# A change to a kernel

A Trainium2 kernel in raw Bass. Each change is traced through the code before it is run; then its result is given, and at the end why.

## The inputs

The reference program's inputs, by name, type and shape:

~~~text
x: float32 [8, 256, 512]
ctx_2048: float32 [8, 256, 512]
g_xattn: float32 [1]
g_ffn: float32 [1]
L0_xattn_time_decay: float32 [512]
L0_xattn_time_first: float32 [512]
L0_ffn_Wg: float32 [512, 4]
L0_ffn_bg: float32 [4]
L0_ffn_W1: float32 [4, 512, 2048]
L0_ffn_W2: float32 [4, 2048, 512]
~~~

## The kernel

This version passes the check below. Parts that the changes do not touch are left out, as marked.

~~~python
from contextlib import ExitStack
import math
import numpy as np
import concourse.bass as bass
from concourse import mybir
P = 128
BATCH, SEQ, D = 8, 256, 512
N = BATCH * SEQ
E, H, TOPK = 4, 2048, 2
CAP = N // E
TT = N // P
CT = D // P
HT = H // P
ST = CAP // P
SPT = SEQ // P
GROUPS = (1, 2, 2, 2, 1)
NG = len(GROUPS)
FIRST = tuple(SPT * sum(GROUPS[:g]) for g in range(NG + 1))
UNITS = NG * CT
UN = 2 * SEQ
RING = 8
SHIFT = 7.5
DIGIT = 3
LANES = 1 << DIGIT
ROUNDS = 10
Q = P // (E * LANES)
HB = 4
WARM = 12
FAR = 10000.0
EPS = 1e-5
START = 4
U_LEAST = -62.0
H_LESS = 512.0
ALU = mybir.AluOpType
ACT = mybir.ActivationFunctionType
AX = mybir.AxisListType
# ... lines 37 to 41 left out
RMAX = bass.bass_isa.ReduceOp.max
C_ID, C_TRI, C_GRP, C_IOTA, C_TOK, C_RESET, C_ONE, C_LANE = 0, 128, 256, 384, 512, 528, 656, 664
C_ALL = C_LANE + ROUNDS
S_TD, S_GATE, S_WG, S_BG = 0, 2 * CT, 2 * CT + 2, 2 * CT + 2 + CT * E
S_ALL = S_BG + E
def shift(r):
    return DIGIT * (ROUNDS - 1 - r)
def tiles_of(g):
    return range(FIRST[g], FIRST[g + 1])
def runs(a, b):
    cuts = [a] + [t for t in range(a + 1, b) if t % RING == 0] + [b]
    return list(zip(cuts[:-1], cuts[1:]))
def group_of(tile):
    return max(g for g in range(NG) if FIRST[g] <= tile)
STATS = {0: (2, 3), 1: (4, 5), 2: (6, 7), 3: (8, 9), 4: (10, 11), 5: (12, 13), 8: (14,), 9: (15,)}
EDGE1 = (0, 2, 4, 6, 10, 14, 16)
SCALES1 = {0: 1, 1: 2, 3: 3, 5: 4, 9: 5}
ROWS_IN = {0: (2, 3), 1: (4, 5), 3: (6,), 4: (7,), 5: (8, 9), 6: (10,), 7: (11,), 8: (12,), 9: (13,),
# ... lines 60 to 62 left out
SUMS = (10, 11, 14, 15)
EDGE2 = (0, 2, 6, 10, 13, 16)
COPY_AT = CT * (NG - 1)
def rows_out(step):
    g = step // CT - 1
    if g < 0:
        return []
    k = step % CT
    tiles = tiles_of(g)
    return [tiles[k]] if k < len(tiles) else []
def constant_table():
    t = np.zeros((P, C_ALL), np.float32)
    t[:, C_ID:C_ID + P] = np.eye(P)
    t[:, C_TRI:C_TRI + P] = np.triu(np.ones((P, P)), 1)
    t[:, C_GRP:C_GRP + P] = np.kron(np.ones((Q, Q)), np.kron(np.eye(E), np.ones((LANES, LANES))))
    t[:, C_ONE:C_ONE + LANES] = np.tile(np.eye(LANES), (P // LANES, 1))
    t[:, C_IOTA:C_IOTA + P] = np.arange(P)
    t[:, C_TOK:C_TOK + TT] = np.arange(TT)[None] * P + np.arange(P)[:, None]
    t[:, C_RESET:C_RESET + 2 * E * TT] = (np.arange(2 * E * TT) % TT != 0)
    lane = np.arange(P, dtype=np.int32)[:, None] % LANES
    t[:, C_LANE:] = np.concatenate([lane << shift(r) for r in range(ROUNDS)], 1).astype(np.int32).view(np.float32)
    return t
def program(nc, x, ctx_in, w1, w2, scalars, consts, out):
    xn2_table = nc.dram_tensor("xn2_table", (N, D), F32, kind="Internal").ap()
# ... lines 87 to 94 left out
    with stack:
        def sb(name, shape, dt=F32):
            return stack.enter_context(nc.sbuf_tensor(name, shape, dt))
        def sem(name):
            return stack.enter_context(nc.semaphore(name))
# ... lines 100 to 104 left out
        ident = cst[:, C_ID:C_ID + P]
# ... lines 106 to 119 left out
        def part(home, at, dims, dt=F32):
            cols = math.prod(dims)
            words = cols * (2 if dt in (F16, BF16) else 4) // 4
            v = home[:, at[0]:at[0] + words]
            at[0] += words
            v = v if dt == F32 else v.bitcast(dt)
            if len(dims) == 2:
                return v.rearrange("p (a b) -> p a b", a=dims[0])
            if len(dims) == 3:
                return v.rearrange("p (a b c) -> p a b c", a=dims[0], b=dims[1])
            return v
# ... lines 131 to 137 left out
        w1_hi = part(early, at, (CT, H), F16)
        w1_lo = part(early, at, (CT, H), F16)
# ... lines 140 to 165 left out
        tok = part(arena, at, (ST, D))
        tok_hi = part(arena, at, (CT, CAP), F16)
        tok_lo = part(arena, at, (CT, CAP), F16)
# ... lines 169 to 172 left out
        hot = part(arena, at, (TT, P), F16)
# ... lines 174 to 203 left out
        flags = sb("flags", [P, 2, E, TT], BF16)
# ... lines 205 to 209 left out
        put = sb("put", [P, E, TT, ST * 4], F16)
# ... lines 211 to 224 left out
        ps = stack.enter_context(nc.psum_tensor("ps", [P, 8, 512], F32))
        PX, PL = 4, 7
        PR = [5, 6] * (TT // 2 - 1) + [3, 0]
        PC, PW, PF, PG, PI = 7, 4, 5, 6, 4
        PT_L = 1
        PH, PY, PT, PT0 = [0, 1, 6, 7], [2, 3], [4, 5], [2, 3, 4, 5]
# ... lines 231 to 302 left out
        b_taken = sem("list_taken")
        c_tok = [sem(f"tokens_landed_{k}") for k in range(ST)]
        c_tokt = sem("tokens_transposed")
        c_tokhi = sem("token_hi_ready")
        c_toklo = sem("token_lo_ready")
        c_wtop = sem("weight_top_ready")
        c_w1sum = sem("w1_magnitudes_summed")
        c_hsc = sem("h_scale_steps")
        c_wall = sem("weight_top_shared")
        c_topt = sem("weight_top_transposed")
        c_first = sem("all_reduce_loaded")
        c_w2sum = sem("w2_magnitudes_summed")
        c_wpow = sem("weight_power_ready")
        c_wpow2 = sem("weight_power_bounded")
        c_wpow3 = sem("weight_power_inverted")
        c_down = sem("weight_scale_ready")
        c_w1hi = sem("w1_hi_ready")
        c_w1lo = sem("w1_lo_ready")
        c_w2hi = sem("w2_hi_ready")
        c_w2lo = sem("w2_lo_ready")
        c_h = sem("h_in_psum")
        c_gelu = sem("gelu_ready")
        c_hhi = sem("h_hi_ready")
        c_hlo = sem("h_lo_ready")
        c_y = sem("y_in_psum")
        c_yscs = sem("yscale_steps")
        c_yout = sem("y_rows_ready")
        c_add = [sem("rows_added_0"), sem("rows_added_1")]
        def start(eng, *sems):
            for x in sems:
                eng.sem_inc(x, START)
        passed = {name: sem(f"passed_{name}") for name in ("pe", "act", "pool", "dve")}
        def hold(eng, name):
            eng.sem_inc(passed[name], 1)
        def pair(u, first, last):
            both = ps[:, 2 * (u % 2):2 * (u % 2) + 2, :].rearrange("p b s -> p (b s)")
            return both[:, first:last]
        def piece_of(t):
            return t if t < SPT else t // 2 + 1 if t < FIRST[2] else FIRST[2] // 2 + group_of(t) - 1
        def length(u):
            return GROUPS[u // CT] * SEQ
        def starts(ap, u):
            return ap.rearrange("p (b s) -> p b s", s=SEQ)[:, :, 0:1]
        block = stack.enter_context(nc.Block())
        @block.sync
        def _(sp):
            def rows_of(v, first, last):
                return v[:, first:last, :]
            for t in range(SPT):
                sp.dma_start(x_sb[:, t:t + 1, :], rows_of(x_v, t, t + 1)).then_inc(s_x[piece_of(t)], 16)
            sp.dma_start(cst[:, 0:C_TRI], consts[:, 0:C_TRI]).then_inc(s_id, 16)
            sp.wait_ge(s_x[piece_of(SPT - 1)], 16)
            for t in range(FIRST[1], FIRST[2], 2):
                sp.dma_start(x_sb[:, t:t + 2, :], rows_of(x_v, t, t + 2)).then_inc(s_x[piece_of(t)], 16)
            a, b = FIRST[1], FIRST[2]
            sp.dma_start(c_sb[:, a:b, :], rows_of(c_v, a, b)).then_inc(s_c[1], 16)
            sp.dma_start(cst[:, C_TRI:], consts[:, C_TRI:]).then_inc(s_cst, 16)
            a, b = FIRST[2], FIRST[3]
            sp.dma_start(x_sb[:, a:b, :], rows_of(x_v, a, b)).then_inc(s_x[piece_of(a)], 16)
            sp.dma_start(c_sb[:, a:RING, :], rows_of(c_v, a, RING)).then_inc(s_c[2], 16)
            for g in range(3, NG):
                a, b = FIRST[g], FIRST[g + 1]
                sp.dma_start(x_sb[:, a:b, :], rows_of(x_v, a, b)).then_inc(s_x[piece_of(a)], 16)
            start(sp, s_w1, s_w2)
            sp.wait_ge(s_m, FIRST[3] - RING)
            sp.dma_start(c_sb[:, 0:FIRST[3] - RING, :], rows_of(c_v, RING, FIRST[3])).then_inc(s_c[3], 16)
            sp.wait_ge(s_m, FIRST[4] - RING)
# ... lines 370 to 373 left out
            def store_x1(g):
                a, b = FIRST[g], FIRST[g + 1]
                sp.wait_ge(s_x1, b)
                sp.dma_start(out_v[:, a:b, :], x_sb[:, a:b, :]).then_inc(s_x1st[g], 16)
            def store_xn2(g):
                a, b = FIRST[g], FIRST[g + 1]
                sp.wait_ge(s_xn2, b)
                for i, j in runs(a, b):
                    sp.dma_start(xn2_v[:, i:j, :], xn2[:, i % RING:i % RING + j - i, :]).then_inc(s_xn2st[g], 16)
            def first_w2(k, groups):
                for g in groups:
                    sp.wait_ge(s_x1st[g], 16)
                a, b = k * HT // CT, (k + 1) * HT // CT
                sp.dma_start(w2_raw[:, a:b, :], w2_v[:, 0, a:b, :]).then_inc(s_w2q[k], 16)
            for g in range(NG - 2):
# ... lines 389 to 397 left out
            first_w2(3, (4,))
            with sp.Fori(1, E) as e:
                sp.wait_ge(c_w1hi, START + e * CT)
                sp.wait_ge(c_w1lo, START + e * CT)
                sp.dma_start(w1_raw[:, :, :], w1_v[:, bass.ds(e, 1)].rearrange("p a k h -> p (a k) h")).then_inc(s_w1, 16)
                sp.wait_ge(c_w2hi, START + e * HT)
                sp.wait_ge(c_w2lo, START + e * HT)
                sp.dma_start(w2_raw[:, :, :], w2_v[:, bass.ds(e, 1)].rearrange("p a t d -> p (a t) d")).then_inc(s_w2, 16)
        @block.tensor
        def _(pe):
            start(pe, b_prefix, c_tokt, c_h, c_y)
            def kv(u):
                g, ct = u // CT, u % CT
                if u >= 2:
                    pe.wait_ge(s_den if GROUPS[g] > 1 else s_num, u - 1)
                for i, t in enumerate(tiles_of(g)):
                    if ct == 0:
# ... lines 415 to 418 left out
                for i, t in enumerate(tiles_of(g)):
                    if ct == 0:
                        pe.wait_ge(s_m, t + 1)
                    last = nc.tensor.transpose(pair(u, i * P, (i + 1) * P), mv[:, t % RING, ct * P:(ct + 1) * P], ident)
                last.then_inc(s_kv, 1)
            def xt(u):
                g, ct = u // CT, u % CT
                if u >= 1:
                    pe.wait_ge(s_x1t, u)
                for i, t in enumerate(tiles_of(g)):
                    last = nc.tensor.transpose(ps[:, PX, i * P:(i + 1) * P], x_sb[:, t, ct * P:(ct + 1) * P], ident)
                last.then_inc(s_xt, 1)
            def residual_rows(t):
                g = group_of(t)
                part_t = slice((t - FIRST[g]) * P, (t - FIRST[g] + 1) * P)
                pe.wait_ge(s_x1t, CT * (g + 1))
                if 2 <= t < FIRST[NG - 1]:
                    pe.wait_ge(s_x1, t - 1)
                for k in range(CT):
                    last = nc.tensor.transpose(ps[:, PR[t], k * P:(k + 1) * P], x1t[:, g % 2, k, part_t], ident)
                last.then_inc(s_row, 1)
            def router(u):
                g, ct, q = u // CT, u % CT, u // CT % (NG - 1)
                cols = slice(0, length(u)) if g < NG - 1 else slice(UN - length(u), UN)
                pe.wait_ge(s_x1t, u + 1)
                if u == 0:
                    pe.wait_ge(setup_d, 6)
                if u == COPY_AT:
                    pe.wait_ge(s_ltc, 1)
                nc.tensor.matmul(ps[32 * q:32 * q + E, PL, cols], wg_c[:, ct, :], x1t[:, g % 2, ct, 0:length(u)],
                                 start=ct == 0, stop=ct == CT - 1).then_inc(s_lgu, 1)
            def router_rows(part):
                pe.wait_ge(s_ltc, part + 1)
                for b in (2 * part, 2 * part + 1):
                    last = nc.tensor.transpose(ps[:, PT_L, b * P:(b + 1) * P], lgt[:, b * P:(b + 1) * P], ident)
                last.then_inc(s_ltt, 1)
            pe.wait_ge(s_id, 16)
            kv(0)
# ... lines 457 to 459 left out
            for k in range(CT):
                last = nc.tensor.matmul(ps[:, PL, 0:E], ones32[:, :], wg_raw[:, k, :], start=k == 0, stop=k == CT - 1)
            last.then_inc(setup_p, 1)
            for u in range(UNITS):
                if u + 2 < UNITS:
# ... lines 465 to 475 left out
            router_rows(1)
            def top_everywhere(count, m, bank):
                pe.wait_ge(c_wtop, START + count)
                nc.tensor.transpose(ps[:, bank, 0:P], wtop[:, m:m + 1].to_broadcast([P, P]), ident).then_inc(c_topt, 1)
            for i in range(TT // Q):
                if i % (TT // Q // 2) == 0:
                    pe.wait_ge(b_wide, i // (TT // Q // 2) + 1)
                last = nc.tensor.transpose(ps[:, 0, i * P:(i + 1) * P], prob_x[:, i, :], ident)
            last.then_inc(b_lanes, 1)
            for r in range(ROUNDS):
                pe.wait_ge(b_spot, r + 1)
                nc.tensor.matmul(ps[:, PC, 0:LANES], group16[:, :], spot[:, :], start=True, stop=True).then_inc(b_lane_n, 1)
                if r == 0:
                    top_everywhere(1, 0, PW)
            pe.wait_ge(b_thr, 1)
            nc.tensor.transpose(ps[:, PW, 0:P], base[:, 0:1].bitcast(F32).to_broadcast([P, P]), ident).then_inc(b_thrall, 1)
            pe.wait_ge(b_flags, START + 2)
            f = flags[:, :, :, :].rearrange("p a e t -> p (a e t)")
            nc.tensor.matmul(ps[:, PF, 0:2 * E * TT], tri16[:, :], f, start=True, stop=True).then_inc(b_prefix, 1)
            nc.tensor.matmul(ps[:, PG, 0:2 * E * TT], ones16[:, :], f, start=True, stop=True).then_inc(b_prefix, 1)
            for t in range(TT):
                if t % (TT // 2) == 0:
                    pe.wait_ge(b_hot, t // (TT // 2) + 1)
                last = nc.tensor.matmul(ps[:, PI, 0:ST * 4], hot[:, t, :], put[:, 0, t, :], start=t == 0, stop=t == TT - 1)
            last.then_inc(b_hotused, 1)
            def next_list(e):
                for t in range(TT):
                    if t % (TT // 2) == 0:
                        pe.wait_ge(b_hot, e * 2 + t // (TT // 2) + 3)
                    last = nc.tensor.matmul(ps[:, PI, 0:ST * 4], hot[:, t, :],
                                            put[:, bass.ds(e + 1, 1), t, :].rearrange("p a c -> p (a c)"),
                                            start=t == 0, stop=t == TT - 1)
                last.then_inc(b_hotused, 1)
            def tokens(done, blocks):
                for s in range(ST):
                    pe.wait_ge(c_tok[s], (done + 1) * 16)
                pe.wait_ge(b_taken, done * 2 + 2)
                for k in blocks:
                    if k >= 2:
                        pe.wait_ge(c_tokhi, START + done * CT + k - 1)
                        pe.wait_ge(c_toklo, START + done * CT + k - 1)
                    for s in range(ST):
                        last = nc.tensor.transpose(ps[:, PT[k % 2], s * P:(s + 1) * P], tok[:, s, k * P:(k + 1) * P], ident)
                    last.then_inc(c_tokt, 1)
            def keep_warm(count):
                for k in range(count):
                    nc.tensor.matmul(ps[:, PH[0], :], w1_hi[:, 0, 0:P], w1_hi[:, 0, 0:CAP], start=True, stop=True)
            def first_tokens():
                pe.wait_ge(c_w1hi, START + CT)
                keep_warm(WARM)
                pe.wait_ge(b_taken, 2)
                for s in range(ST):
                    if s > 0:
                        keep_warm(2)
                    pe.wait_ge(c_tok[s], 16)
                    for k in range(CT):
                        last = nc.tensor.transpose(ps[:, PT0[k], s * P:(s + 1) * P], tok[:, s, k * P:(k + 1) * P], ident)
                        if s == ST - 1:
                            last.then_inc(c_tokt, 1)
            def up_product(e):
                pe.wait_ge(c_w1hi, START + (e + 1) * CT)
                hold(pe, "pe")
                with pe.Fori(0, HT // HB) as g:
                    pe.wait_ge(c_w1lo, START + e * CT + g + 1)
                    for q in range(HB):
                        pe.wait_ge(c_gelu, START + e * HT + g * HB + q - HB + 1)
                        at = bass.ds((g * HB + q) * P, P)
                        n = 0
                        for k in range(CT):
                            if q == 0:
                                pe.wait_ge(c_tokhi, START + e * CT + k + 1)
                                pe.wait_ge(c_toklo, START + e * CT + k + 1)
                            for w, t in ((w1_hi, tok_hi), (w1_hi, tok_lo), (w1_lo, tok_hi)):
                                last = nc.tensor.matmul(ps[:, PH[q], :], w[:, k, at], t[:, k, :],
                                                        start=n == 0, stop=n == 3 * CT - 1)
                                n += 1
                        last.then_inc(c_h, 1)
            def down_block(e, s):
                pe.wait_ge(c_yout, START + e * ST + max(s - 1, 0))
                for t in range(HT):
                    if s == 0:
                        pe.wait_ge(c_hhi, START + e * HT + t + 1)
                        pe.wait_ge(c_hlo, START + e * HT + t + 1)
                        pe.wait_ge(c_w2hi, START + e * HT + t + 1)
                        pe.wait_ge(c_w2lo, START + e * HT + t + 1)
                    for n, (h, w) in enumerate(((h_hi, w2_hi), (h_hi, w2_lo), (h_lo, w2_hi))):
                        last = nc.tensor.matmul(ps[:, PY[s % 2], :], h[:, t, s * P:(s + 1) * P], w[:, t, :],
                                                start=t == 0 and n == 0, stop=t == HT - 1 and n == 2)
                last.then_inc(c_y, 1)
            top_everywhere(2, 1, PC)
            first_tokens()
            with pe.Fori(0, E - 1) as e:
                up_product(e)
                next_list(e)
                down_block(e, 0)
                down_block(e, 1)
                tokens(e + 1, (0, 1))
                down_block(e, 2)
                tokens(e + 1, (2, 3))
                down_block(e, 3)
            up_product(E - 1)
            for s in range(ST):
                down_block(E - 1, s)
        @block.scalar
        def _(act):
            act.dma_start(small[:, :], scalars).then_inc(s_small, 16)
            for t in range(SPT):
                act.dma_start(c_sb[:, t:t + 1, :], c_v[:, t:t + 1, :]).then_inc(s_c0[t], 16)
            nc.scalar.preload_act_table(ACT.Tanh)
            act.wait_ge(s_small, 16)
            nc.scalar.activation(tgate[:, :], gates, ACT.Tanh).then_inc(setup_a, 1)
            nc.scalar.preload_act_table_set("natural_log_exp_and_others")
            def first_scale(t):
                act.wait_ge(s_mv1, t + 1)
                nc.scalar.activation(var1[:, t:t + 1], mv1[:, t, 1:2], ACT.Ln, bias=eps[:, :]).then_inc(s_lnv, 1)
                act.wait_ge(s_lnv, t + 1)
                nc.scalar.activation(r1[:, t:t + 1], var1[:, t:t + 1], ACT.Exp, scale=-0.5).then_inc(s_r0, 1)
            def set_decay(k, part):
                act.wait_ge(s_zero, k + 1)
                v = decay[:, k, part * UN:(part + 1) * UN].rearrange("p (b s) -> p b s", s=SEQ)[:, :, 1:SEQ]
                nc.scalar.activation(v, v, ACT.Identity, bias=chan[:, 1, k:k + 1]).then_inc(s_decay, 1)
            def exp_rows(t):
                if t < SPT:
                    act.wait_ge(s_nb0, t + 1)
                    act.wait_ge(s_r0, t + 1)
                else:
                    act.wait_ge(s_nb, 2 * max(g for g in range(len(EDGE1)) if EDGE1[g] <= t))
                if t >= RING:
                    act.wait_ge(s_kv, CT * (group_of(t - RING) + 1))
                nc.scalar.activation(ek[:, t % RING, :], x_sb[:, t, :], ACT.Exp,
                                     bias=nb1[:, t:t + 1], scale=r1[:, t:t + 1]).then_inc(s_ek, 1)
# ... lines 607 to 618 left out
            for k in range(CT):
                set_decay(k, 0)
            start(act, c_tokhi, c_w1hi, c_w2hi, c_gelu, c_w2sum, c_w1sum)
            def take_rows(t):
                act.wait_ge(s_row, t + 1)
                if t >= FIRST[NG - 1]:
                    act.wait_ge(s_bn2, t - EDGE2[NG - 1] + 1)
                nc.scalar.activation(x_sb[:, t, :], ps[:, PR[t], :], ACT.Copy, accum_out=sum2[:, t:t + 1]).then_inc(s_x1, 1)
            def sum_squares(t):
                act.wait_ge(s_x1, t + 1)
                nc.scalar.activation(neg2[:, t:t + 1], sum2[:, t:t + 1], ACT.Copy, scale=-1.0 / D).then_inc(s_neg2, 1)
                act.wait_ge(s_neg2, t + 1)
                nc.scalar.activation(square[:, :], x_sb[:, t, :], ACT.Square, bias=neg2[:, t:t + 1],
                                     accum_out=sq2[:, t:t + 1]).then_inc(s_sq2, 1)
            def one_over_den(u):
                cols = slice(0, length(u))
                act.wait_ge(s_den, u + 1)
                if u >= 2:
                    act.wait_ge(s_y, u - 1)
                nc.scalar.activation(rden[:, u % 2, cols], den[:, u % 2, cols], ACT.Ln,
                                     scale=chan[:, 5, u % CT:u % CT + 1]).then_inc(s_ln, 1)
                act.wait_ge(s_ln, u + 1)
                nc.scalar.activation(rden[:, u % 2, cols], rden[:, u % 2, cols], ACT.Exp, scale=-1.0).then_inc(s_r, 1)
            def router_copy(part):
                act.wait_ge(s_lgu, COPY_AT if part == 0 else UNITS)
                some = slice(part * UN // 2, (part + 1) * UN // 2)
                nc.scalar.copy(lgt[:, some], ps[:, PL, some]).then_inc(s_ltc, 1)
            def w1_half_row(j):
                act.wait_ge(s_w1, START + 16)
                if j >= 2:
                    act.wait_ge(c_w1sum, START + j - 1)
                nc.scalar.activation(burnt[:, j % 2, :], w1_raw[:, j // 2, j % 2 * (H // 2):(j % 2 + 1) * (H // 2)], ACT.Abs,
                                     scale=1.0 / H, accum_out=wmax[:, 0, j:j + 1]).then_inc(c_w1sum, 1)
# ... lines 652 to 675 left out
            def w1_high(e):
                act.wait_ge(c_down, START + 2 * e + 1)
                for k in range(CT):
                    nc.scalar.activation(w1_hi[:, k, :], w1_raw[:, k, :], ACT.Copy, scale=down[:, 0:1]).then_inc(c_w1hi, 1)
            def w1_magnitudes(e):
                act.wait_ge(s_w1, START + (e + 1) * 16)
                act.wait_ge(c_hlo, START + e * HT)
                for k in range(CT):
                    act.wait_ge(c_w1sum, START + 2 * CT + (e - 1) * CT + max(k - 1, 0))
                    nc.scalar.activation(spent[:, k % 2, :], w1_raw[:, k, :], ACT.Abs, scale=1.0 / H,
                                         accum_out=wmax[:, 0, k:k + 1]).then_inc(c_w1sum, 1)
            def w2_magnitudes(e, parts=range(CT)):
                act.wait_ge(c_hlo, START + e * HT)
                if not isinstance(e, int) or e > 0:
                    act.wait_ge(s_w2, START + e * 16)
                for k in parts:
                    if isinstance(e, int) and e == 0:
                        act.wait_ge(s_w2q[k], 16)
                    some = w2_raw[:, k * HT // CT:(k + 1) * HT // CT, :].rearrange("p a b -> p (a b)")
                    act.wait_ge(c_w2sum, START + e * CT + max(k - 1, 0))
                    nc.scalar.activation(spent[:, k % 2, :], some, ACT.Abs, scale=1.0 / (HT * D // CT),
                                         accum_out=wmax[:, 1, k:k + 1]).then_inc(c_w2sum, 1)
            def token_high(done, blocks, bank=PT * 2):
                for k in blocks:
                    act.wait_ge(c_tokt, START + done * CT + k + 1)
                    nc.scalar.copy(tok_hi[:, k, :], ps[:, bank[k], :]).then_inc(c_tokhi, 1)
            def gelu_and_w2(e):
                act.wait_ge(c_down, START + 2 * e + 2)
                act.wait_ge(c_y, START + e * ST)
                hold(act, "act")
                with act.Fori(0, HT // HB) as g:
                    for q in range(HB):
                        at = g * HB + q
                        nc.scalar.activation(w2_hi[:, bass.ds(at, 1), :].rearrange("p a d -> p (a d)"),
                                             w2_raw[:, bass.ds(at, 1), :].rearrange("p a d -> p (a d)"),
                                             ACT.Copy, scale=down[:, 1:2]).then_inc(c_w2hi, 1)
                        act.wait_ge(c_h, START + e * HT + at + 1)
                        act.wait_ge(c_hlo, START + e * HT + g * HB + q - HB + 1)
                        nc.scalar.activation(h_f[:, q, :], ps[:, PH[q], :], ACT.Gelu,
                                             scale=up[:, 0:1]).then_inc(c_gelu, 1)
            nc.scalar.preload_act_table(ACT.Gelu)
            act.wait_ge(s_kv, UNITS)
            act.wait_ge(s_m, TT)
            w2_magnitudes(0, (0, 1))
            w1_high(0)
            w2_magnitudes(0, (2, 3))
            token_high(0, range(CT), PT0)
            with act.Fori(0, E - 1) as e:
                gelu_and_w2(e)
                act.wait_ge(c_h, START + (e + 1) * HT)
                w1_magnitudes(e + 1)
                w1_high(e + 1)
                token_high(e + 1, (0, 1))
                w2_magnitudes(e + 1)
                token_high(e + 1, (2, 3))
            gelu_and_w2(E - 1)
        @block.gpsimd
        def _(pool):
            start(pool, c_wall)
            nc.gpsimd.memset(mhalf[:, :], -0.5).then_inc(s_mhalf, 1)
            pool.wait_ge(s_mhalf, 1)
            nc.gpsimd.tensor_scalar(var2[:, :], mhalf[:, :], 1.0, None, ALU.add).then_inc(s_mhalf, 1)
            pool.wait_ge(s_mhalf, 2)
            def scales1(g):
                some = slice(EDGE1[g], EDGE1[g + 1])
                pool.wait_ge(s_mv1, EDGE1[g + 1])
                hold(pool, "pool")
                nc.gpsimd.tensor_scalar(var1[:, some], mv1[:, some, 1], EPS, None, ALU.add).then_inc(s_var1, 1)
                pool.wait_ge(s_var1, g)
                nc.gpsimd.tensor_tensor(r1[:, some], var1[:, some], mhalf[:, some], ALU.pow).then_inc(s_r1, 1)
                pool.wait_ge(s_r1, g)
                nc.gpsimd.tensor_tensor(nb1[:, some], mv1[:, some, 0], r1[:, some], ALU.mult).then_inc(s_nb, 1)
                pool.wait_ge(s_nb, 2 * g - 1)
                nc.gpsimd.tensor_scalar(nb1[:, some], nb1[:, some], -1.0, -SHIFT, ALU.mult, ALU.add).then_inc(s_nb, 1)
            def m_rows(t):
                if t < FIRST[2]:
                    pool.wait_ge(s_c[1], 16)
                elif t < RING:
                    pool.wait_ge(s_c[2], 16)
                else:
                    pool.wait_ge(s_c[group_of(t) + 1 if t >= FIRST[3] else 3], 16)
                pool.wait_ge(s_ek, t + 1)
                if t == SPT:
                    pool.wait_ge(s_m, SPT)
                hold(pool, "pool")
                nc.gpsimd.tensor_tensor(mv[:, t % RING, :], ek[:, t % RING, :], c_sb[:, t % RING, :], ALU.mult).then_inc(s_m, 1)
            def quotient(u):
                cols = slice(0, length(u))
                pool.wait_ge(s_r, u + 1)
                pool.wait_ge(s_num, u + 1)
                if u >= 2:
                    pool.wait_ge(s_x1t, u - 1)
                nc.gpsimd.tensor_tensor(y_a[:, u % 2, cols], num[:, u % 2, cols], rden[:, u % 2, cols], ALU.mult).then_inc(s_y, 1)
            def scales2(g):
                some = slice(EDGE2[g], EDGE2[g + 1])
                if g < NG - 1:
                    pool.wait_ge(s_sq2, EDGE2[g + 1])
                    hold(pool, "pool")
                    nc.gpsimd.tensor_scalar(var2[:, some], sq2[:, some], 1.0 / D, EPS, ALU.mult, ALU.add).then_inc(s_var2, 1)
                else:
                    pool.wait_ge(s_mv2, EDGE2[g + 1] - EDGE2[g])
                    hold(pool, "pool")
                    nc.gpsimd.tensor_scalar(var2[:, some], mv2[:, :, 1], EPS, None, ALU.add).then_inc(s_var2, 1)
                pool.wait_ge(s_var2, g + 1)
                nc.gpsimd.tensor_tensor(r2_all[:, some], var2[:, some], mhalf[:, some], ALU.pow).then_inc(s_r2, 1)
                if g == NG - 1:
                    nc.gpsimd.tensor_scalar(neg2[:, some], mv2[:, :, 0], -1.0, None, ALU.mult).then_inc(s_neg2, 1)
            def norm2(t):
                pool.wait_ge(s_r2, max(g for g in range(NG) if EDGE2[g] <= t) + 1)
                if t >= EDGE2[NG - 1]:
                    pool.wait_ge(s_neg2, EDGE2[NG - 1] + 1)
                if t >= RING:
                    g = group_of(t - RING)
                    pool.wait_ge(s_xn2st[g], 16 * len(runs(FIRST[g], FIRST[g + 1])))
                hold(pool, "pool")
                nc.gpsimd.tensor_scalar(xn2[:, t % RING, :], x_sb[:, t, :], neg2[:, t:t + 1], r2_all[:, t:t + 1],
                                        ALU.add, ALU.mult).then_inc(s_xn2, 1)
# ... lines 793 to 806 left out
            def share_top(count, m):
                pool.wait_ge(c_wtop, START + count)
                pool.wait_ge(c_wpow, START + count - 1)
                hold(pool, "pool")
                nc.gpsimd.partition_all_reduce(wall[:, m:m + 1], wtop[:, m:m + 1], P, RMAX).then_inc(c_wall, 1)
            def gather(e):
                pool.wait_ge(b_taken, 2 * e + 1)
                hold(pool, "pool")
                for s in range(ST):
                    nc.gpsimd.indirect_dma_start(tok[:, s, :], None, xn2_table,
                                                 bass.IndirectOffsetOnAxis(ap=idx[:, e, s:s + 1], axis=0),
                                                 bounds_check=N - 1, compute_op=ALU.bypass).then_inc(c_tok[s], 16)
            def scatter(e, tiles):
                for s in tiles:
                    pool.wait_ge(c_yout, START + e * ST + s + 1)
                    hold(pool, "pool")
                    nc.gpsimd.indirect_dma_start(out_rows, bass.IndirectOffsetOnAxis(ap=idx[:, e, s:s + 1], axis=0),
                                                 y_c[:, s % 2, :], None,
                                                 bounds_check=N - 1, compute_op=ALU.add).then_inc(c_add[s % 2], 16)
            def added(e):
                for n in range(2):
                    pool.wait_ge(c_add[n], (e + 1) * 16 * ST // 2)
# ... lines 829 to 837 left out
            for e in range(E - 1):
                pool.wait_ge(c_tokt, START + (e + 1) * CT)
                gather(e + 1)
                share_top(2 * e + 3, 0)
# ... lines 842 to 848 left out
        def _(dve):
# ... lines 850 to 852 left out
            def moments(t):
                dve.wait_ge(s_x[piece_of(t)], 16)
                nc.vector.bn_stats(bn1[:, t, :], x_sb[:, t, :]).then_inc(s_bn1, 1)
            def gather_moments(t):
                dve.wait_ge(s_bn1, t + 1)
                nc.vector.bn_aggr(mv1[:, t, :], bn1[:, t, :]).then_inc(s_mv1, 1)
            def scan(u):
                size = 2 * length(u)
                dve.wait_ge(s_kv, u + 1)
                if u < CT or u == CT:
                    dve.wait_ge(s_decay, u + 1 if u < CT else 2 * CT)
                if u >= 2:
                    dve.wait_ge(s_num, u - 1)
                nc.vector.tensor_tensor_scan(state[:, u % 2, 1:size + 1], decay[:, u % CT, 0:size], pair(u, 0, size),
                                             0.0, ALU.mult, ALU.add).then_inc(s_scan, 1)
            def set_starts(u):
                size = 2 * length(u)
                dve.wait_ge(s_scan, u + 1)
                nc.vector.tensor_copy(starts(state[:, u % 2, 0:size], u), starts(pair(u, 0, size), u)).then_inc(s_fix, 1)
            def sums(u):
                n, size, c = u % 2, length(u), chan[:, 3, u % CT:u % CT + 1]
                dve.wait_ge(s_fix, u + 1)
                if u >= 2:
                    dve.wait_ge(s_ln, u - 1)
                nc.vector.scalar_tensor_tensor(den[:, n, 0:size], state[:, n, size:2 * size], c, pair(u, size, 2 * size),
                                               ALU.mult, ALU.add).then_inc(s_den, 1)
                if u >= 2:
                    dve.wait_ge(s_y, u - 1)
                nc.vector.scalar_tensor_tensor(num[:, n, 0:size], state[:, n, 0:size], c, pair(u, 0, size),
                                               ALU.mult, ALU.add).then_inc(s_num, 1)
            def residual(u):
                g, ct, size = u // CT, u % CT, length(u)
                dve.wait_ge(s_y, u + 1)
                dve.wait_ge(s_xt, u + 1)
                if g >= 2:
                    dve.wait_ge(s_row, FIRST[g - 1])
                    dve.wait_ge(s_lgu, CT * (g - 1))
                nc.vector.scalar_tensor_tensor(x1t[:, g % 2, ct, 0:size], y_a[:, u % 2, 0:size], chan[:, 6, ct:ct + 1],
                                               ps[:, PX, 0:size], ALU.mult, ALU.add).then_inc(s_x1t, 1)
            def clear_decay(k):
                nc.vector.memset(decay[:, k, :], 0.0).then_inc(s_zero, 1)
            def first_shift(t):
                dve.wait_ge(s_neg0, t + 1)
                dve.wait_ge(s_r0, t + 1)
                nc.vector.tensor_scalar(nb1[:, t:t + 1], r1[:, t:t + 1], neg2[:, t:t + 1], -SHIFT, ALU.mult, ALU.add).then_inc(s_nb0, 1)
            def negated_mean(t):
                dve.wait_ge(s_mv1, t + 1)
                nc.vector.tensor_scalar(neg2[:, t:t + 1], mv1[:, t, 0:1], -1.0, None, ALU.mult).then_inc(s_neg0, 1)
            def first_m_rows(t):
                dve.wait_ge(s_c0[t], 16)
                dve.wait_ge(s_ek, t + 1)
                nc.vector.tensor_tensor(mv[:, t, :], ek[:, t, :], c_sb[:, t, :], ALU.mult).then_inc(s_m, 1)
# ... lines 905 to 909 left out
            dve.wait_ge(s_small, 16)
            nc.vector.tensor_scalar(chan[:, 2, :], td[:, 1, :], U_LEAST, None, ALU.max).then_inc(setup_d, 1)
            dve.wait_ge(setup_d, 3)
            nc.vector.tensor_scalar(chan[:, 4, :], chan[:, 2, :], 0.0, SHIFT, ALU.min, ALU.add).then_inc(setup_d, 1)
# ... lines 914 to 923 left out
            dve.wait_ge(setup_a, 5)
            nc.vector.tensor_scalar(chan[:, 6, :], chan[:, 5, :], tgate[:, 0:1], None, ALU.mult).then_inc(setup_d, 1)
            for u in range(UNITS):
                scan(u)
# ... lines 928 to 935 left out
                if u == 0:
# ... lines 937 to 939 left out
                    nc.vector.tensor_tensor(wg_c[:, :, :], wg_raw[:, :, :], wg_mean[:, :].unsqueeze(1).to_broadcast([P, CT, E]),
                                            ALU.subtract).then_inc(setup_d, 1)
            residual(UNITS - 1)
            for i, t in enumerate(range(EDGE2[NG - 1], TT)):
# ... lines 944 to 953 left out
            def step(ins, of=1):
                steps[0] += of
                ins.then_inc(b_dve, 1)
                dve.wait_ge(b_dve, steps[0])
            def over_experts(ap):
                return ap.unsqueeze(2).to_broadcast([P, TT, E])
# ... lines 960 to 976 left out
            step(nc.vector.tensor_reduce(lmax[:, :], lg[:, :, :], AX.X, ALU.max))
            nc.vector.tensor_tensor(pex[:, :, :], lg[:, :, :], over_experts(lmax[:, :]), ALU.subtract).then_inc(b_shift, 1)
            mine = lg[:, :, :].unsqueeze(3).to_broadcast([P, TT, E, E])
            theirs = lg[:, :, :].unsqueeze(2).to_broadcast([P, TT, E, E])
# ... lines 981 to 1001 left out
            def widest(count, m, bank):
                dve.wait_ge(c_topt, count)
                nc.vector.tensor_reduce(wall[:, m:m + 1], ps[:, bank, 0:P], AX.X, ALU.max).then_inc(c_wall, 1)
            def power_of(count, m):
                dve.wait_ge(c_wall, START + count)
                nc.vector.tensor_scalar(wpow[:, m:m + 1].bitcast(I32), wall[:, m:m + 1].bitcast(I32), 0x7F800000, None,
                                        ALU.bitwise_and).then_inc(c_wpow, 1)
            def bounded_power(count, m):
                dve.wait_ge(c_wpow, START + count)
                nc.vector.tensor_scalar(wpow[:, m:m + 1], wpow[:, m:m + 1], 2.0 ** -100, 0.125, ALU.max, ALU.mult).then_inc(c_wpow2, 1)
            def scales_of(count, m):
                dve.wait_ge(c_wpow2, START + count)
                nc.vector.tensor_copy(up[:, m:m + 1], wpow[:, m:m + 1]).then_inc(c_wpow3, 1)
                nc.vector.reciprocal(down[:, m:m + 1], wpow[:, m:m + 1]).then_inc(c_down, 1)
            def h_scales(n):
                dve.wait_ge(c_wpow2, START + 2 * n + 1)
                nc.vector.tensor_scalar(h_up[:, :], wpow[:, 0:1], H_LESS, None, ALU.mult).then_inc(c_hsc, 1)
                dve.wait_ge(c_hsc, START + 2 * n + 1)
                nc.vector.reciprocal(h_down[:, :], h_up[:, :]).then_inc(c_hsc, 1)
                dve.wait_ge(c_hsc, START + 2 * n + 2)
            def power_scale(count, m):
                power_of(count, m)
                bounded_power(count, m)
                scales_of(count, m)
                dve.wait_ge(c_down, START + count)
# ... lines 1027 to 1044 left out
            def lane(r):
                return cst[:, C_LANE + r:C_LANE + r + 1].bitcast(I32)
# ... lines 1047 to 1053 left out
            for r in range(ROUNDS):
                if r == 0:
                    bound = cst[:, C_LANE:C_LANE + 1]
                else:
                    dve.wait_ge(b_cand, r)
                    bound = cand[:, 0:1].bitcast(F32)
                nc.vector.tensor_scalar(scratch, spread, bound, None, ALU.is_ge, ALU.add, accum_out=cnt[:, 0:1]).then_inc(b_cnt, 1)
                if r == 1:
                    nc.vector.tensor_copy(base[:, 0:1], digit[:, 0:1]).then_inc(b_base, 1)
# ... lines 1063 to 1067 left out
                dve.wait_ge(b_cnt, r + 1)
                nc.vector.tensor_scalar(spot[:, :], cst[:, C_ONE:C_ONE + LANES], cnt[:, 0:1], None, ALU.mult).then_inc(b_spot, 1)
                between(r)
                dve.wait_ge(b_lane_n, r + 1)
# ... lines 1072 to 1084 left out
            thr_b = ps[:, PW, 0:E * LANES].rearrange("p (e l) -> p e l", e=E)[:, :, 0:1].to_broadcast([P, E, TT])
            nc.vector.tensor_tensor(flags[:, 0], prob_e, thr_b, ALU.is_gt).then_inc(b_flags, 1)
            nc.vector.tensor_tensor(flags[:, 1], prob_e, thr_b, ALU.is_equal).then_inc(b_flags, 1)
            dve.wait_ge(b_prefix, START + 2)
            step(nc.vector.tensor_copy(tot[:, :], ps[:, PG, 0:2 * E * TT]))
# ... lines 1090 to 1097 left out
            step(nc.vector.scalar_tensor_tensor(posi[:, :, :], pos[:, 0], FAR, pos[:, 1], ALU.add, ALU.add))
            nc.vector.tensor_scalar(slot_b[:, :, :], posi[:, :, :], P - 1, None, ALU.bitwise_and).then_inc(b_dve, 1)
            step(nc.vector.tensor_scalar(slot_a[:, :, :], posi[:, :, :], 7, None, ALU.logical_shift_right), 2)
            step(nc.vector.tensor_tensor(in_a[:, :, :, :], slot_a[:, :, :].unsqueeze(3).to_broadcast([P, E, TT, ST]),
                                         cst[:, C_IOTA:C_IOTA + ST].unsqueeze(1).unsqueeze(1).to_broadcast([P, E, TT, ST]),
                                         ALU.is_equal))
            def slots(e):
                nc.vector.tensor_tensor(put[:, e, :, :].rearrange("p t (a c) -> p t a c", a=ST),
                                        in_a[:, e].unsqueeze(3).to_broadcast([P, TT, ST, 4]),
                                        vals[:, e].unsqueeze(2).to_broadcast([P, TT, ST, 4]), ALU.mult)
                if e >= 1:
                    dve.wait_ge(b_hotused, e)
                for n in range(2):
                    half = slice(n * TT // 2, (n + 1) * TT // 2)
                    nc.vector.tensor_tensor(hot[:, half, :],
                                            cst[:, C_IOTA:C_IOTA + P].unsqueeze(1).to_broadcast([P, TT // 2, P]),
                                            slot_b[:, e, half].unsqueeze(2).to_broadcast([P, TT // 2, P]),
                                            ALU.is_equal).then_inc(b_hot, 1)
            def take_list(e):
                dve.wait_ge(b_hotused, e + 1)
                lists = ps[:, PI, 0:ST * 4].rearrange("p (a c) -> p a c", a=ST)
                nc.vector.tensor_copy(idx[:, e, :], lists[:, :, 0]).then_inc(b_taken, 1)
                nc.vector.tensor_copy(kept[:, 0, :], lists[:, :, 3]).then_inc(b_p, 1)
                dve.wait_ge(b_p, e * 2 + 1)
                nc.vector.scalar_tensor_tensor(kept[:, 1, :], kept[:, 0, :], 1.0 / 2048, lists[:, :, 2], ALU.mult, ALU.add).then_inc(b_p, 1)
                dve.wait_ge(b_p, e * 2 + 2)
                nc.vector.scalar_tensor_tensor(plist[:, e, :], kept[:, 1, :], 1.0 / 2048, lists[:, :, 1], ALU.mult, ALU.add).then_inc(b_taken, 1)
            def w1_top(e):
                dve.wait_ge(c_w1sum, START + 2 * CT + e * CT)
                nc.vector.tensor_reduce(wtop[:, 0:1], wmax[:, 0, 0:CT], AX.X, ALU.max).then_inc(c_wtop, 1)
            def w2_top(e):
                dve.wait_ge(c_w2sum, START + (e + 1) * CT)
                nc.vector.tensor_reduce(wtop[:, 1:2], wmax[:, 1, 0:CT], AX.X, ALU.max).then_inc(c_wtop, 1)
            def w1_low(e, parts):
                dve.wait_ge(c_w1hi, START + (e + 1) * CT)
                for q in parts:
                    some = slice(q * CAP, (q + 1) * CAP)
                    nc.vector.scalar_tensor_tensor(w1_lo[:, :, some], w1_raw[:, :, some], down[:, 0:1], w1_hi[:, :, some],
                                                   ALU.mult, ALU.subtract).then_inc(c_w1lo, 1)
            def token_low(done, blocks, bank=PT * 2):
                for k in blocks:
                    dve.wait_ge(c_tokhi, START + done * CT + k + 1)
                    nc.vector.tensor_tensor(tok_lo[:, k, :], ps[:, bank[k], :], tok_hi[:, k, :], ALU.subtract).then_inc(c_toklo, 1)
            def halves_of_h_and_w2(e, first, last):
                hold(dve, "dve")
                with dve.Fori(first, last) as g:
                    for q in range(HB):
                        at = g * HB + q
                        one = bass.ds(at, 1)
                        def row(ap):
                            return ap[:, one, :].rearrange("p a d -> p (a d)")
                        dve.wait_ge(c_w2hi, START + e * HT + at + 1)
                        nc.vector.scalar_tensor_tensor(row(w2_lo), row(w2_raw), down[:, 1:2], row(w2_hi),
                                                       ALU.mult, ALU.subtract).then_inc(c_w2lo, 1)
                        dve.wait_ge(c_gelu, START + e * HT + at + 1)
                        nc.vector.tensor_scalar(row(h_hi), h_f[:, q, :], h_down[:, 0:1], None, ALU.mult).then_inc(c_hhi, 1)
                        dve.wait_ge(c_hhi, START + e * HT + at + 1)
                        nc.vector.scalar_tensor_tensor(row(h_lo), h_f[:, q, :], h_down[:, 0:1], row(h_hi),
                                                       ALU.mult, ALU.subtract).then_inc(c_hlo, 1)
            def row_scale(e):
                nc.vector.tensor_scalar(yscale[:, :], plist[:, e, :], tgate[:, 1:2], h_up[:, 0:1],
                                        ALU.mult, ALU.mult).then_inc(c_yscs, 1)
                dve.wait_ge(c_yscs, START + 2 * e + 1)
                nc.vector.tensor_scalar(yscale[:, :], yscale[:, :], up[:, 1:2], None, ALU.mult).then_inc(c_yscs, 1)
                dve.wait_ge(c_yscs, START + 2 * e + 2)
            def take_y(e, s):
                dve.wait_ge(c_y, START + e * ST + s + 1)
                if e > 0 or s >= 2:
                    dve.wait_ge(c_add[s % 2], 16 * (e * (ST // 2) + s // 2))
                nc.vector.tensor_scalar(y_c[:, s % 2, :], ps[:, PY[s % 2], :], yscale[:, s:s + 1], None, ALU.mult).then_inc(c_yout, 1)
            slots(0)
            take_list(0)
            w2_top(0)
            widest(2, 1, PC)
            power_scale(2, 1)
            h_scales(0)
            dve.wait_ge(c_tok[1], 16)
            w1_low(0, (0,))
            token_low(0, range(CT), PT0)
            w1_low(0, (1, 2, 3))
            for e in range(E - 1):
                dve.wait_ge(c_y, START + e * ST)
                halves_of_h_and_w2(e, 0, 2)
                slots(e + 1)
                halves_of_h_and_w2(e, 2, HT // HB)
                take_list(e + 1)
                row_scale(e)
                take_y(e, 0)
                w1_top(e + 1)
                power_scale(e * 2 + 3, 0)
                h_scales(e + 1)
                w1_low(e + 1, (0, 1))
                take_y(e, 1)
                token_low(e + 1, (0, 1))
                w1_low(e + 1, (2, 3))
                take_y(e, 2)
                token_low(e + 1, (2, 3))
                w2_top(e + 1)
                power_scale(e * 2 + 4, 1)
                take_y(e, 3)
            dve.wait_ge(c_y, START + (E - 1) * ST)
            halves_of_h_and_w2(E - 1, 0, HT // HB)
            row_scale(E - 1)
            for s in range(ST):
                take_y(E - 1, s)
_INS = ["x", "ctx_2048", "L0_ffn_W1", "L0_ffn_W2"]
def scalar_table(inputs):
    def channels(a):
        return np.asarray(a).reshape(CT, P, -1).transpose(1, 0, 2).reshape(P, -1)
    def same(a):
        return np.broadcast_to(np.asarray(a).reshape(1, -1), (P, np.asarray(a).size))
    return np.ascontiguousarray(np.concatenate([
        channels(inputs["L0_xattn_time_decay"]), channels(inputs["L0_xattn_time_first"]), same(inputs["g_xattn"]),
        same(inputs["g_ffn"]), channels(inputs["L0_ffn_Wg"]), same(inputs["L0_ffn_bg"])], 1))
def kernel(**inputs):
    import concourse.bacc as bacc
    from concourse.bass_utils import run_bass_kernel_spmd
    nc = bacc.Bacc("TRN2", target_bir_lowering=False, num_devices=1)
    arrays, args = {}, []
    for name in _INS:
        a = np.ascontiguousarray(inputs[name])
        arrays[f"in_{name}"] = a
        args.append(nc.dram_tensor(f"in_{name}", a.shape, mybir.dt.from_np(a.dtype), kind="ExternalInput").ap())
    arrays["in_scalars"] = scalar_table(inputs)
    args.append(nc.dram_tensor("in_scalars", (P, S_ALL), F32, kind="ExternalInput").ap())
    arrays["in_constants"] = constant_table()
    args.append(nc.dram_tensor("in_constants", (P, C_ALL), F32, kind="ExternalInput").ap())
    args.append(nc.dram_tensor("result", (BATCH, SEQ, D), F32, kind="ExternalOutput").ap())
    program(nc, *args)
    r = run_bass_kernel_spmd(nc, [arrays], core_ids=[0])
    return r.results[0]["result"]
~~~

## The check

Each version is built for the chip and then run in the instruction-level simulator with its race detector on. The run must end, and the outputs must be finite and agree with the reference within bounds. A version can fail by a data race, a semaphore race, a deadlock, NaN or inf, wrong values, a read of memory that it has not written, or a refusal by the build. The simulator fills memory that was never written with NaN and refuses most reads of bytes that still belong to an earlier tile.

## Change 1, to the kernel above

~~~diff
--- before.py
+++ after.py
@@ -339,6 +339,12 @@
             return both[:, first:last]
         def piece_of(t):
             return t if t < SPT else t // 2 + 1 if t < FIRST[2] else FIRST[2] // 2 + group_of(t) - 1
+        def half_tile(s, k):
+            return ps[:, PT0[s // 2 * 2 + k // 2], (k % 2 * 2 + s % 2) * P:(k % 2 * 2 + s % 2 + 1) * P]
+        def half_pair(n):
+            first = n // 2 * CAP // 2
+            return (ps[:, PT0[n], :].rearrange("p (a c) -> p a c", a=2),
+                    (slice(None), slice(n % 2 * 2, n % 2 * 2 + 2), slice(first, first + CAP // 2)))
         def length(u):
             return GROUPS[u // CT] * SEQ
         def starts(ap, u):
@@ -502,8 +508,9 @@
                 for t in range(TT):
                     if t % (TT // 2) == 0:
                         pe.wait_ge(b_hot, e * 2 + t // (TT // 2) + 3)
-                    last = nc.tensor.matmul(ps[:, PI, 0:ST * 4], hot[:, t, :],
-                                            put[:, bass.ds(e + 1, 1), t, :].rearrange("p a c -> p (a c)"),
+                    some = put[:, e + 1, t, :] if isinstance(e, int) else \
+                        put[:, bass.ds(e + 1, 1), t, :].rearrange("p a c -> p (a c)")
+                    last = nc.tensor.matmul(ps[:, PI, 0:ST * 4], hot[:, t, :], some,
                                             start=t == 0, stop=t == TT - 1)
                 last.then_inc(b_hotused, 1)
             def tokens(done, blocks):
@@ -522,6 +529,7 @@
                     nc.tensor.matmul(ps[:, PH[0], :], w1_hi[:, 0, 0:P], w1_hi[:, 0, 0:CAP], start=True, stop=True)
             def first_tokens():
                 pe.wait_ge(c_w1hi, START + CT)
+                top_everywhere(2, 1, PC)
                 keep_warm(WARM)
                 pe.wait_ge(b_taken, 2)
                 for s in range(ST):
@@ -529,13 +537,33 @@
                         keep_warm(2)
                     pe.wait_ge(c_tok[s], 16)
                     for k in range(CT):
-                        last = nc.tensor.transpose(ps[:, PT0[k], s * P:(s + 1) * P], tok[:, s, k * P:(k + 1) * P], ident)
-                        if s == ST - 1:
+                        last = nc.tensor.transpose(half_tile(s, k), tok[:, s, k * P:(k + 1) * P], ident)
+                        if s % 2 == 1 and k % 2 == 1:
                             last.then_inc(c_tokt, 1)
-            def up_product(e):
+            def first_group():
+                def product(w, t, k, q, cols, **flags):
+                    return nc.tensor.matmul(ps[:, PH[q], cols], w[:, k, q * P:(q + 1) * P], t[:, k, cols], **flags)
+                for half in range(2):
+                    cols = slice(half * CAP // 2, (half + 1) * CAP // 2)
+                    for k in range(CT):
+                        if k % 2 == 0:
+                            pe.wait_ge(c_tokhi, START + 2 * half + k // 2 + 1)
+                        for q in range(HB):
+                            product(w1_hi, tok_hi, k, q, cols, start=k == 0, stop=False)
+                    for k in range(CT):
+                        if k % 2 == 0:
+                            pe.wait_ge(c_toklo, START + 2 * half + k // 2 + 1)
+                        for q in range(HB):
+                            product(w1_hi, tok_lo, k, q, cols, start=False, stop=False)
+                pe.wait_ge(c_w1lo, START + 1)
+                for q in range(HB):
+                    for k in range(CT):
+                        last = product(w1_lo, tok_hi, k, q, slice(0, CAP), start=False, stop=k == CT - 1)
+                    last.then_inc(c_h, 1)
+            def up_product(e, first=0):
                 pe.wait_ge(c_w1hi, START + (e + 1) * CT)
                 hold(pe, "pe")
-                with pe.Fori(0, HT // HB) as g:
+                with pe.Fori(first, HT // HB) as g:
                     pe.wait_ge(c_w1lo, START + e * CT + g + 1)
                     for q in range(HB):
                         pe.wait_ge(c_gelu, START + e * HT + g * HB + q - HB + 1)
@@ -562,10 +590,7 @@
                         last = nc.tensor.matmul(ps[:, PY[s % 2], :], h[:, t, s * P:(s + 1) * P], w[:, t, :],
                                                 start=t == 0 and n == 0, stop=t == HT - 1 and n == 2)
                 last.then_inc(c_y, 1)
-            top_everywhere(2, 1, PC)
-            first_tokens()
-            with pe.Fori(0, E - 1) as e:
-                up_product(e)
+            def next_expert(e):
                 next_list(e)
                 down_block(e, 0)
                 down_block(e, 1)
@@ -573,6 +598,13 @@
                 down_block(e, 2)
                 tokens(e + 1, (2, 3))
                 down_block(e, 3)
+            first_tokens()
+            first_group()
+            up_product(0, 1)
+            next_expert(0)
+            with pe.Fori(1, E - 1) as e:
+                up_product(e)
+                next_expert(e)
             up_product(E - 1)
             for s in range(ST):
                 down_block(E - 1, s)
@@ -719,7 +751,9 @@
             w2_magnitudes(0, (0, 1))
             w1_high(0)
             w2_magnitudes(0, (2, 3))
-            token_high(0, range(CT), PT0)
+            for n in range(CT):
+                act.wait_ge(c_tokt, START + n + 1)
+                nc.scalar.copy(tok_hi[half_pair(n)[1]], half_pair(n)[0]).then_inc(c_tokhi, 1)
             with act.Fori(0, E - 1) as e:
                 gelu_and_w2(e)
                 act.wait_ge(c_h, START + (e + 1) * HT)
@@ -1171,10 +1205,11 @@
             widest(2, 1, PC)
             power_scale(2, 1)
             h_scales(0)
-            dve.wait_ge(c_tok[1], 16)
-            w1_low(0, (0,))
-            token_low(0, range(CT), PT0)
-            w1_low(0, (1, 2, 3))
+            for n in range(CT):
+                dve.wait_ge(c_tokhi, START + n + 1)
+                there = half_pair(n)[1]
+                nc.vector.tensor_tensor(tok_lo[there], half_pair(n)[0], tok_hi[there], ALU.subtract).then_inc(c_toklo, 1)
+            w1_low(0, (0, 1, 2, 3))
             for e in range(E - 1):
                 dve.wait_ge(c_y, START + e * ST)
                 halves_of_h_and_w2(e, 0, 2)
~~~

### Trace

1. The hunks in order.
- `half_tile`, `half_pair`: new views of PSUM banks `PT0 = [2, 3, 4, 5]` and of `tok_hi`/`tok_lo`.
- `next_list`: the slice of `put` accepts an int `e`.
- `first_tokens`: `top_everywhere(2, 1, PC)` (bank 7, `c_topt`) moves after the `c_w1hi` wait. Transposes land in the new layout, and `c_tokt` increments in other places.
- `first_group`: new matmuls into `PH = [0, 1, 6, 7]` in two column halves, with waits on `c_tokhi`, `c_toklo`, `c_w1lo` and increments of `c_h`.
- `up_product` gains `first`. The expert loop is split into expert 0, `Fori(1, E - 1)` and the last expert.
- Scalar: four copies by `half_pair(n)`.
- Vector: `dve.wait_ge(c_tok[1], 16)` goes; four subtractions by half precede all of `w1_low(0, ...)`.

2. Do the two new views name the same bytes? For s=0,k=0: bank 2, columns 0:128. For s=1,k=1: bank `PT0[0]` = 2, columns (2+1)*128 = 384:512. For s=3,k=3: bank `PT0[3]` = 5, columns 384:512. `half_pair(0)` splits bank 2 into a=2 pieces of 256, a being k%2 and each piece holding s%2. Its target is k 0:2, columns 0:256. `half_pair(3)` gives k 2:4 and first = 3//2*512//2 = 256, so 256:512. The shapes [P, 2, 256] agree. This closes.

3. Counts of `c_tokt`: s=1 gives k=1 and k=3, and s=3 gives the same, four in all, in the order n=0,1,2,3. Bank 2 is complete at the first, since s=0 and s=1 with k=0,1 are done and MATMULs complete in program order per the Trainium skill's TensorE page. The scalar wait `START + n + 1` meets that. While ACT reads bank 2, PE may write banks 3, 4 and 5 and warm bank 0, none the same. DVE subtracts bank n after `c_tokhi` n+1, while ACT is on bank n+1. No collision there. The total stays CT = 4, so `START + done * CT` stays right for later experts.

4. Does the split loop keep its counts? `first_group` increments `c_h` 4 times, and `up_product(0, 1)` runs g=1,2,3 with 4 each: 12, total 16 = HT. At g=1, q=0 the wait is `c_gelu` ≥ START+0+4+0-4+1 = START+1, so bank 0 has been read. `Fori(1, E - 1)` runs e=1,2, and the last expert is 3. `put[:, e + 1, t, :]` for e=0 is [P, 16], the shape of the rearranged form. `w1_lo` for q<4 needs columns 0:512, which `w1_low` writes in part 0 with CAP = 512, and `c_w1lo` START+1 covers them. These close.

5. Is there a cycle in the moved `top_everywhere`? It waits `c_wtop` START+2, from `w2_top(0)`, which waits `c_w2sum` START+4, from ACT after `w1_high(0)`. `c_w1hi` therefore does not depend on it. DVE's `widest` gets `c_topt` 2 and continues to the subtractions, which need only `c_tokhi`. No deadlock.

6. Are the banks that `first_group` overwrites free? Banks 0 and 1 were consumed by earlier DVE work, and bank 6 (`PG`) is read in the step that fills `tot`, long before `b_taken` 2 on the in-order DVE queue. Bank 7 differs. PE writes it with `top_everywhere(2, 1, PC)`. DVE reads it in `widest(2, 1, PC)`: `tensor_reduce(wall[:, m:m + 1], ps[:, bank, 0:P], ...)`. `first_group` writes `ps[:, PH[3], 0:256]`, also bank 7, as soon as `c_tokhi` ≥ START+1.

7. What stands between that read and that write? PE passes `b_taken` 2 (DVE, incremented before `widest`), `c_tok[s]` (the gather, released by `b_taken` 1) and `c_tokhi` (ACT). ACT's printed chain is `c_tokt`, from PE, after the `w2_magnitudes` and `w1_high(0)`, whose `c_down` START+1 is the earlier power. `widest` raises `c_wall`, which in the printed lines only `power_of` on DVE awaits for this count; `c_down` START+2 is first awaited by ACT in `gelu_and_w2`. Pool lines 829 to 837 and ACT lines 652 to 675 are left out; nothing printed suggests an edge from `widest` there.

8. What ordered it before the change? `up_product` waited at q=0 for `c_toklo` START+1 before any matmul, and DVE raised that after `widest`, so q=3 into bank 7 came later. In `first_group` the same wait stands after the whole hi·hi pass of half 0: q=3 has already written bank 7 four times. The edge is lost. The read of bank 7 columns 0:128 and the write of columns 0:256 are unordered, although time usually separates them. The Trainium skill's PSUM page asks for semaphores by bank × quadrant, and here even the bytes overlap.

9. Do the accumulation flags hold? Half 0 issues `start=k == 0` on columns 0:256 of each bank. Half 1 issues `start=True` again on columns 256:512 of the same bank, with M=128, so all quadrants. The Trainium skill's PSUM page says `first_mm` clears the written bits of the whole 2 KiB bank on those quadrants, not only of the columns written. Half 0's bits are then clear. The last pass, `w1_lo · tok_hi` over `slice(0, CAP)` with `start=False`, finds columns 0:256 clear at k=0 and overwrites them, adding only k=1..3 afterwards. Half 0 keeps just the small low-order term. h is wrong for expert 0's first 256 slots in the four first h tiles. On a chip that is certain and finite, and the outputs would differ.

10. The removed `c_tok[1]` wait: the DVE chain still reaches the data through `c_tokhi` ← `c_tokt` ← `c_tok[s]`, so no read loses its producer. `tok_hi` half 1 is written while PE reads half 0, in disjoint columns. Both close.

11. Weighing: two faults stand. The wrong sums of step 9 are one of them. The bank 7 race of steps 7 and 8 is met sooner, in half 0's first pass, and a detector that works by ordering sees it on every schedule, since no semaphore path exists in the printed lines. The run is expected to stop on the race.

Verdict before the run: it fails with a data race (chance of passing: 3 in 100).

### Result

The version failed with a data race.

~~~text
PsumBankConflict: PSUM bank conflict (core 0): PE WRITE(ps) and the earlier DVE READ(ps) both use PSUM bank 7, partitions 0-31, and nothing orders them: the earlier instruction is DVE instruction #277 and engine PE is only synchronized with DVE instructions through #276.
Prior Instruction I-4337 : DVE TensorReduce wait:S[weight_top_transposed]>=2 out=[dt.float32@wall_set+1:[[2, 128], [1, 1]]] in=[dt.float32@ps_set+3584:[[4096, 128], [1, 128]]] op=AluOpType.max axis=AxisListType.X  update:S[weight_top_shared]++1
Current Instruction I-657 :  PE Matmult out=[dt.float32@ps_set+3584:[[4096, 128], [1, 256]]] in=[dt.float16@arena_set+36864:[[49152, 128], [1, 256]], dt.float16@early_set+384:[[16384, 128], [1, 128]]] start_tensor_calc=True stop_tensor_calc=False tile_size=(128, 128) tile_position=(0, 0) 
~~~

## Trying a fix

Steps 7 and 8 found it: the PE write I-657 into bank 7 is ordered only through DVE #276, while `widest` is #277, I-4337. PE must wait for its increment, `c_wall` at `START + 2`, before `first_group`. Step 9's cleared bits need mending too: `start` only in half 0.

~~~diff
--- before.py
+++ after.py
@@ -544,4 +544,5 @@
                 def product(w, t, k, q, cols, **flags):
                     return nc.tensor.matmul(ps[:, PH[q], cols], w[:, k, q * P:(q + 1) * P], t[:, k, cols], **flags)
+                pe.wait_ge(c_wall, START + 2)
                 for half in range(2):
                     cols = slice(half * CAP // 2, (half + 1) * CAP // 2)
@@ -550,5 +551,5 @@
                             pe.wait_ge(c_tokhi, START + 2 * half + k // 2 + 1)
                         for q in range(HB):
-                            product(w1_hi, tok_hi, k, q, cols, start=k == 0, stop=False)
+                            product(w1_hi, tok_hi, k, q, cols, start=half == 0 and k == 0, stop=False)
                     for k in range(CT):
                         if k % 2 == 0:
~~~

The wait covers the bank 7 read. Its transpose precedes it on PE, so no cycle forms, and `share_top(3, 0)` raises `c_wall` only after a later `w1_top`. Half 1 finds its columns' bits cleared by half 0 and overwrites; the final pass then adds everywhere. The remaining risk is a second race in the new halves, or one through left-out arena aliases, that the first fault hid; it seems small. Chance of passing: 85 in 100.

The patched version passed the check.

The run confirms that with both edits no race is reported and the outputs agree with the reference; it was not run on a chip, and neither edit was tested alone. The wait cures the bank 7 fault with a real order. It also holds back q = 0 to 2, whose banks `widest` does not read, so that possible overlap is given up; a wait before the first q = 3 product would also serve.

## Why change 1 failed

Two engines in one PSUM bank and quadrant need an order, as the message and the Trainium skill's PSUM page require. In the passing kernel `up_product` waited for both `c_w1lo` and `c_toklo` before its first matmul, and DVE raises both after `widest`, so bank 7 was safe.

On a chip an overlap raises `PSUM_COLLISION` with wrong reads, and an earlier write changes the maximum; whether timing reaches either was not run.

The flag has its own rule from the same page: a start flag clears the written bits of the whole bank on the quadrants written, and a later matmul without it overwrites where the bit is clear. No run showed that fault by itself.

The trace in hindsight. Steps 6 to 8 decided it and hold: bank 7 is shared, and the `c_toklo` wait comes after four q = 3 matmuls. The message settles the open doubt of step 7: no left-out line orders the pair. Step 6's claim on banks 0 and 1 rests on left-out readers, and step 8's "time usually separates them" is a guess. Step 9's second fault stands by the PSUM page, but the failing run stopped before showing it.

To carry over. When a matmul group is split so that it starts before a wait that used to precede it, check every PSUM bank and quadrant it writes for another engine's last read or write there. Find a wait that still orders the matmuls after that access: on the semaphore it raises itself, or on one raised only after it has completed. When column halves of one bank become separate passes, a start flag in the second half must not come while any later matmul still has to add to the first half; here it is enough that only the first matmul in the bank carries the flag.
